# Slab 2's three-way bf16 split moved from the first pipeline step into the prologue, with the matching load order and step guards

A Trainium2 kernel in raw Bass, reviewed for correctness before it was run.

## The reference

~~~python
import numpy as np
import jax
import jax.numpy as jnp
def _softmax(x, axis=-1):
    return jax.nn.softmax(x, axis=axis)
def _gelu(x):
    return jax.nn.gelu(x, approximate=True)
def _silu(x):
    return jax.nn.silu(x)
def _sigmoid(x):
    return jax.nn.sigmoid(x)
def _layernorm(x, axis=-1, eps=1e-05):
    m = jnp.mean(x, axis=axis, keepdims=True)
    v = jnp.var(x, axis=axis, keepdims=True)
    return (x - m) / jnp.sqrt(v + eps)
def _scatter_add(tgt, idx, src, axis=0):
    return tgt.at[idx].add(src)
def _segment_sum(src, seg, n):
    return jax.ops.segment_sum(src, seg, n)
kernel_name = 'mk_rec_standalone_d1_rec_r8_ae1014'
def setup_inputs(seed: int=0):
    np.random.seed(seed)
    _w = jnp.asarray
    def _rec_inputs():
        import jax
        import jax.numpy as jnp
        _rk = jax.random.key(seed)
        r_x0 = -0.000520686 + 1.00062 * jax.random.normal(jax.random.fold_in(_rk, 1), (2048, 32, 32), jnp.float32)
        return r_x0
    r_x0 = _rec_inputs()
    def _L0_rec_setup():
        import jax, jax.numpy as jnp
        import numpy as np
        B, M, D = (256, 32, 32)
        H1, H2 = (128, 64)
        def _cin_layer(x0, x, kernel):
            m = x0.shape[1]
            h_prev = x.shape[1]
            W = kernel.reshape(m, h_prev, kernel.shape[1])
            return jnp.einsum('bmd,bhd,mho->bod', x0, x, W)
        key = jax.random.key(seed)
        ks = jax.random.split(key, 5)
        x0 = jax.random.normal(ks[0], (B, M, D), dtype=jnp.float32)
        k1 = jax.random.normal(ks[1], (M * M, M), dtype=jnp.float32) * 0.05
        k2 = jax.random.normal(ks[2], (M * M, H1), dtype=jnp.float32) * 0.05
        k3 = jax.random.normal(ks[3], (M * H1, H2), dtype=jnp.float32) * 0.05
        kf = jax.random.normal(ks[4], (M + H1 + H2, 1), dtype=jnp.float32) * 0.05
        return {'x0': x0, 'k1': k1, 'k2': k2, 'k3': k3, 'kf': kf}
    _L0_rec_all = _L0_rec_setup()
    _L0_rec_in = {k: v for k, v in _L0_rec_all.items() if k in ('k1', 'k2', 'k3', 'kf')}
    del _L0_rec_all
    return {'r_x0': r_x0, 'L0_rec_k1': _L0_rec_in['k1'], 'L0_rec_k2': _L0_rec_in['k2'], 'L0_rec_k3': _L0_rec_in['k3'], 'L0_rec_kf': _L0_rec_in['kf']}
def reference(r_x0, L0_rec_k1, L0_rec_k2, L0_rec_k3, L0_rec_kf):
    import jax
    import jax.numpy as jnp
    def _L0_rec_ref(x0, k1, k2, k3, kf):
        import jax, jax.numpy as jnp
        import numpy as np
        B, M, D = (256, 32, 32)
        H1, H2 = (128, 64)
        def _cin_layer(x0, x, kernel):
            m = x0.shape[1]
            h_prev = x.shape[1]
            W = kernel.reshape(m, h_prev, kernel.shape[1])
            return jnp.einsum('bmd,bhd,mho->bod', x0, x, W)
        x = x0
        finals = []
        for k in (k1, k2, k3):
            x = _cin_layer(x0, x, k)
            finals.append(jnp.sum(x, axis=-1))
        finals = jnp.concatenate(finals, axis=-1)
        logit = finals @ kf
        return logit
    y = _L0_rec_ref(r_x0, L0_rec_k1, L0_rec_k2, L0_rec_k3, L0_rec_kf)
    return y
_drawn_inputs = setup_inputs
def setup_inputs(seed=0):
    import zlib
    import numpy as np
    out = dict(_drawn_inputs(seed))
    spreads = {}
    factors = {}
    for name, (base, spread) in spreads.items():
        noise = np.random.default_rng([zlib.crc32(name.encode()), seed]).standard_normal(out[name].shape)
        drawn = base * np.exp(spread * noise) if base else spread * noise
        out[name] = jnp.asarray(drawn.astype(out[name].dtype))
    for name, factor in factors.items():
        out[name] = (out[name] * factor).astype(out[name].dtype)
    return out
~~~

## The kernel before

This version passed the check below.

~~~python
from contextlib import ExitStack
import numpy as np
import concourse.bass as bass
from concourse import mybir
F32 = mybir.dt.float32
BF16 = mybir.dt.bfloat16
ALU = mybir.AluOpType
ACT = mybir.ActivationFunctionType
AX = mybir.AxisListType
B, M, D = 2048, 32, 32
H1, H2 = 128, 64
G = M
Q = 4
P = Q * M
CHUNK = 512
CHUNKS = 4
SLAB = CHUNKS * CHUNK
SLABS = B * D // SLAB
PAIR = SLAB // 2
BCH = CHUNK // D
WRAP = 2 * M
NBUF = 4
PARTS = 3
K3_PARTS = 4
ZERO, A, B_, C = (0, 0), (9, 2), (6, 6), (7, 8)
UV, UW, VW, WW = range(4)
TILES = 4
FIRST = {UV: (ZERO, A), UW: (ZERO, B_), VW: (A, C), WW: (B_, C)}
SECOND = {UW: (ZERO, C), VW: (A, B_)}
HALFWAY = slice((Q - 1) * M, P)
def index(pair, q, i):
    return tuple((i + first + step * q) % M for first, step in pair)
def rows_of_tables():
    orders = [[index(FIRST[t], q, i) for q in range(Q) for i in range(M)] for t in range(TILES)]
    rows = [[a * M + c for a, c in o] for o in orders] + [[c * M + a for a, c in o] for o in orders]
    return np.array(rows + [[(p % M) * (M + 1) for p in range(P)]])
def selections():
    pick = np.zeros((M, Q, M), np.float32)
    fold = np.zeros((Q, M, M), np.float32)
    home, fix = {}, np.zeros((P, 2, 2, P), np.float32)
    for q in range(Q):
        for i in range(M):
            for m in index((B_, C), q, i):
                pick[m, q, i] += 1
                fold[q, i, m] += 1
            for n, t in enumerate((UV, WW)):
                home[frozenset(index(FIRST[t], q, i))] = (n, q * M + i)
    for source, t in enumerate((UW, VW)):
        for q in range(Q):
            for i in range(M):
                n, row = home[frozenset(index(SECOND[t], q, i))]
                fix[q * M + i, n, source, row] += 1
    return (np.tile(pick.reshape(M, P), (CHUNKS, 1)),
            np.concatenate([fix.reshape(P, 4 * P), fold.reshape(P, M)], axis=1))
def last_of(kf3):
    kz = np.zeros((P, 3 * M), np.float32)
    kz[0:H2, M] = kz[H2:, M + 1] = kf3
    kz[:, 2 * M:] = np.tile(np.eye(M, dtype=np.float32), (Q, 1))
    return kz
def wait(engine, semaphore, value):
    if not isinstance(value, int) or value > 0:
        engine.wait_ge(semaphore, value)
def cin_kernel(nc, u_rows, v_rows, x_chunks, k1g, k2t, k3p, kz, kf, pick, fixes, out, t_tab):
    with ExitStack() as ctx:
        def sb(name, shape, dt=F32):
            return ctx.enter_context(nc.sbuf_tensor(name, shape, dt))
        def pb(name, shape):
            return ctx.enter_context(nc.psum_tensor(name, shape, F32))
        def sem(name):
            return ctx.enter_context(nc.semaphore(name))
        us = [sb(f"u_{n}", [P, SLAB]) for n in range(NBUF)]
        vs = [sb(f"v_{n}", [P, SLAB]) for n in range(NBUF)]
        xc = [sb(f"xc_{n}", [P, CHUNK]) for n in range(NBUF)]
        split = [sb(f"split_{p}", [P, PARTS, CHUNK], BF16) for p in range(2)]
        low = [sb(f"low_{p}", [P, CHUNK]) for p in range(2)]
        feat = [sb(f"feat_{p}", [P, SLAB]) for p in range(2)]
        prod = [sb(f"prod_{p}", [P, TILES, SLAB]) for p in range(2)]
        ysb = [sb(f"ysb_{p}", [P, CHUNK]) for p in range(2)]
        xy = [sb(f"xy_{p}", [P, CHUNK]) for p in range(2)]
        k3s = us[NBUF - 1][:].rearrange("p (k h) -> p k h", h=H1)
        k2s = vs[NBUF - 1][:, 0:M * G]
        kzs = sb("kzs", [P, 3 * M])
        vts = sb("vts", [P, H1])
        idle = sb("idle", [P, CHUNK], BF16)
        vk = sb("vk", [H1, M + 1])
        ts = sb("ts", [M + 1, M * G])
        k1s = sb("k1s", [P, 2 * TILES + 1, G])
        tl = sb("tl", [P, TILES, G])
        tr = sb("tr", [P, TILES, G])
        td = sb("td", [M, G])
        w = sb("w", [P, TILES, 2 * G])
        wf = sb("wf", [P, G])
        kf1 = sb("kf1", [P, 1])
        pick32 = sb("pick32", [P, P])
        picks = sb("picks", [P, P], BF16)
        fixs = sb("fixs", [P, 4 * P + M])
        ones = sb("ones", [P, CHUNKS])
        sums = sb("sums", [P, SLABS * BCH])
        result = sb("result", [CHUNKS, SLABS * BCH])
        acc = [[pb(f"acc_{p}_{h}", [P, CHUNK]) for h in range(2)] for p in range(2)]
        rot = pb("rot", [P, SLAB])
        vt_ps, v_ps = acc[0][1][:, 0:H1], acc[1][1][:, 0:M]
        t_ps = [acc[0][1][2 * M * n:2 * M * n + M + 1, :] for n in range(2)]
        fixes_ps = [acc[1][h][:, 0:2 * G].rearrange("p (n g) -> p n g", g=G) for h in range(2)]
        fold_ps = [acc[1][0][2 * M:3 * M, 2 * G:3 * G], acc[1][1][0:M, 2 * G:3 * G]]
        k2_in, kf2_in, kf1_in = (sem(n) for n in ("k2_in", "kf2_in", "kf1_in"))
        kz_in, k3_in = sem("kz_in"), [sem(f"k3_in{n}") for n in range(K3_PARTS)]
        pick_in, fix_in, k1_in = sem("pick_in"), sem("fix_in"), sem("k1_in")
        first_in = [sem(f"first_in{half}") for half in range(2)]
        uv_in = [sem(f"uv_in{n}") for n in range(NBUF)]
        xc_in = [sem(f"xc_in{n}") for n in range(NBUF)]
        feat_in = [sem(f"feat_in{p}") for p in range(2)]
        t_out, t_first_in, t_last_in, td_in, lin_in = (
            sem(n) for n in ("t_out", "t_first_in", "t_last_in", "td_in", "lin_in"))
        stored = sem("stored")
        cleared, idle_ready, ones_ready = sem("cleared"), sem("idle_ready"), sem("ones_ready")
        vt_ready, vts_ready, v_done, v_ready = (sem(n) for n in ("vt_ready", "vts_ready", "v_done", "v_ready"))
        t_ready, ts_ready = sem("t_ready"), sem("ts_ready")
        w_ready = [sem(f"w_ready{h}") for h in range(2)]
        fix_ready = [sem(f"fix_ready{h}") for h in range(2)]
        fixed = [sem(f"fixed{h}") for h in range(2)]
        fold_ready = [sem(f"fold_ready{h}") for h in range(2)]
        wf_ready = [sem(f"wf_ready{h}") for h in range(2)]
        picks_ready = sem("picks_ready")
        high_ready, mid_ready = sem("high_ready"), sem("mid_ready")
        low_ready, split_ready = sem("low_ready"), sem("split_ready")
        rot_ready = sem("rot_ready")
        uv_ready = sem("uv_ready")
        squares_ready = sem("squares_ready")
        products_ready = sem("products_ready")
        feat_ready = sem("feat_ready")
        acc_ready = sem("acc_ready")
        y_ready = sem("y_ready")
        xy_ready = sem("xy_ready")
        sums_ready = sem("sums_ready")
        logits_ready, result_ready = sem("logits_ready"), [sem(f"result_ready{n}") for n in range(2)]
        block = ctx.enter_context(nc.Block())
        def rows_of(x, s, rows, columns, first=0, width=None):
            return bass.AP(tensor=x.tensor, offset=s * (P * columns) + first,
                           ap=[[columns, rows], [1, width or columns]])
        def table(left, right):
            (a, da), (c, dc) = left, right
            return bass.AP(tensor=t_tab.tensor, offset=(a * WRAP + c) * G,
                           ap=[[(da * WRAP + dc) * G, Q], [(WRAP + 1) * G, M], [1, G]])
        def store_t(engine, copy):
            engine.dma_start(whole[copy * M:(copy + 1) * M, :].rearrange("p (copy n) -> p copy n", copy=2),
                             ts[0:M, :].rearrange("p (one n) -> p one n", one=1).to_broadcast([M, 2, M * G])
                             ).then_inc(t_out, 16)
        def pair(n):
            return slice(n * PAIR, (n + 1) * PAIR)
        def chunk(c):
            return slice(c * CHUNK, (c + 1) * CHUNK)
        def quad(c):
            return slice(c * M, (c + 1) * M)
        whole = t_tab.rearrange("p m g -> p (m g)")
        K3_COUNT = M // 2 // K3_PARTS
        LOGIT_PARTS = [(0, SLABS - 1), (SLABS - 1, SLABS)]
        @block.sync
        def _(sp):
            def load_xc(s, n):
                sp.dma_start(xc[n][:], rows_of(x_chunks, s, P, CHUNK)).then_inc(xc_in[n], 16)
            def load(s, n):
                sp.dma_start(us[n][:], rows_of(u_rows, s, P, SLAB)).then_inc(uv_in[n], 16)
                sp.dma_start(vs[n][:], rows_of(v_rows, s, P, SLAB)).then_inc(uv_in[n], 16)
            for n in range(K3_PARTS):
                ks = slice(n * K3_COUNT, (n + 1) * K3_COUNT)
                sp.dma_start(k3s[:, ks, :], k3p[:, ks, :]).then_inc(k3_in[n], 16)
            sp.dma_start(k2s, k2t).then_inc(k2_in, 16)
            load_xc(0, 0)
            sp.dma_start(k1s[:], k1g).then_inc(k1_in, 16)
            for r, x in ((us, u_rows), (vs, v_rows)):
                sp.dma_start(r[0][:, pair(1)], rows_of(x, 0, P, SLAB, PAIR, PAIR)).then_inc(first_in[1], 16)
            sp.dma_start(fixs[:], fixes).then_inc(fix_in, 16)
            load_xc(1, 1)
            for r, x in ((us, u_rows), (vs, v_rows)):
                sp.dma_start(r[0][:, pair(0)], rows_of(x, 0, P, SLAB, 0, PAIR)).then_inc(first_in[0], 16)
            sp.wait_ge(ts_ready, 2)
            store_t(sp, 0)
            sp.wait_ge(t_out, 32)
            sp.dma_start(tl[:, UW, :], table(*FIRST[UW])).then_inc(t_first_in, 16)
            sp.dma_start(tr[:, UW, :], table(*FIRST[UW][::-1])).then_inc(t_first_in, 16)
            sp.dma_start(tl[:, WW, :], table(*FIRST[WW])).then_inc(t_last_in, 16)
            sp.dma_start(tr[:, WW, :], table(*FIRST[WW][::-1])).then_inc(t_last_in, 16)
            load(1, 1)
            for s in range(2, NBUF):
                load_xc(s, s)
                load(s, s)
            def fetch(s, n):
                sp.wait_ge(split_ready, s - NBUF + 1)
                load_xc(s, n)
                read = 4 * (s - NBUF + 1)
                sp.wait_ge(uv_ready, read)
                sp.wait_ge(products_ready, read)
                sp.wait_ge(feat_ready, s - NBUF + 1)
                load(s, n)
            for n in range(NBUF):
                fetch(NBUF + n, n)
            with sp.Fori(2, SLABS // NBUF) as it:
                for n in range(NBUF):
                    fetch(NBUF * it + n, n)
            for n, (s0, s1) in enumerate(LOGIT_PARTS):
                sp.wait_ge(result_ready[n], 1)
                sp.dma_start(bass.AP(tensor=out.tensor, offset=s0 * CHUNKS * BCH,
                                     ap=[[BCH, CHUNKS], [CHUNKS * BCH, s1 - s0], [1, BCH]]),
                             result[:, s0 * BCH:s1 * BCH].rearrange("c (s n) -> c s n", n=BCH)).then_inc(stored, 16)
            sp.wait_ge(stored, 32)
        @block.scalar
        def _(act):
            def square_w(s, p, n):
                nc.scalar.activation(prod[p][:, WW, pair(n)], rot[:, pair(n)], ACT.Square).then_inc(squares_ready, 1)
            def square_fields(s, p, n):
                wait(act, acc_ready, s - 1)
                nc.scalar.activation(feat[p][:], us[n][:], ACT.Square).then_inc(feat_ready, 1)
            def place_fields(s, p):
                fields = bass.AP(tensor=u_rows.tensor, offset=s * (P * SLAB), ap=[[SLAB, M], [1, SLAB]])
                act.wait_ge(feat_ready, s + 1)
                act.dma_start(feat[p][quad(1), :], fields).then_inc(feat_in[p], 16)
            def split_high(s, p, n):
                wait(act, rot_ready, s - 1)
                nc.scalar.activation(split[p][:, 0, :], xc[n][:], ACT.Copy).then_inc(high_ready, 1)
            def split_mid(s, p):
                act.wait_ge(low_ready, s + 1)
                nc.scalar.activation(split[p][:, 1, :], low[p][:], ACT.Copy).then_inc(mid_ready, 1)
            def take_y(s, p):
                act.wait_ge(acc_ready, s + 1)
                wait(act, xy_ready, s - 1)
                nc.scalar.activation(ysb[p][:], acc[p][1][:], ACT.Identity, bias=kf1[:]).then_inc(y_ready, 1)
            act.dma_start(kzs[:], kz).then_inc(kz_in, 16)
            act.dma_start(vk[:, M:M + 1], kf[M:M + H1, :]).then_inc(kf2_in, 16)
            act.dma_start(kf1[:], bass.AP(tensor=kf.tensor, offset=0, ap=[[0, CHUNKS], [1, M], [1, 1]])
                          ).then_inc(kf1_in, 16)
            act.dma_start(pick32[:], pick).then_inc(pick_in, 16)
            act.wait_ge(xc_in[0], 16)
            split_high(0, 0, 0)
            split_mid(0, 0)
            act.wait_ge(t_ready, 1)
            nc.scalar.copy(ts[:, CHUNK:], t_ps[1]).then_inc(ts_ready, 1)
            act.wait_ge(ts_ready, 2)
            store_t(act, 1)
            act.wait_ge(rot_ready, 1)
            square_w(0, 0, 0)
            act.wait_ge(xc_in[1], 16)
            split_high(1, 1, 1)
            act.wait_ge(t_out, 32)
            act.dma_start(tl[:, VW, :], table(*FIRST[VW])).then_inc(t_first_in, 16)
            act.dma_start(tr[:, VW, :], table(*FIRST[VW][::-1])).then_inc(t_first_in, 16)
            act.wait_ge(products_ready, 2)
            square_w(0, 0, 1)
            split_mid(1, 1)
            act.dma_start(tl[:, UV, :], table(*FIRST[UV])).then_inc(t_last_in, 16)
            act.dma_start(tr[:, UV, :], table(*FIRST[UV][::-1])).then_inc(t_last_in, 16)
            act.wait_ge(cleared, 1)
            act.dma_start(wf[quad(1), :], ts[M:M + 1, :]).then_inc(lin_in, 16)
            for half in range(2):
                act.wait_ge(first_in[half], 32)
            square_fields(0, 0, 0)
            place_fields(0, 0)
            act.wait_ge(kf1_in, 16)
            def step(it, n):
                s = NBUF * it + n
                p, q = n % 2, (n + 1) % 2
                if not isinstance(s, int) or s >= 1:
                    take_y(s - 1, q)
                if not isinstance(s, int) or s + 1 < SLABS:
                    act.wait_ge(rot_ready, s + 2)
                    wait(act, acc_ready, s)
                    square_w(s + 1, q, 0)
                    m, turn = (n + 1) % NBUF, it + (n + 1) // NBUF
                    wait(act, uv_in[m], 32 * turn + (32 if m else 0))
                    if not isinstance(s, int) or s + 2 < SLABS:
                        after = (n + 2) % NBUF
                        act.wait_ge(xc_in[after], 16 * (it + (n + 2) // NBUF + 1))
                        split_high(s + 2, p, after)
                    square_fields(s + 1, q, m)
                    act.wait_ge(products_ready, 4 * (s + 1) + 2)
                    square_w(s + 1, q, 1)
                    place_fields(s + 1, q)
                    if not isinstance(s, int) or s + 2 < SLABS:
                        split_mid(s + 2, p)
            for n in range(NBUF):
                step(0, n)
            with act.Fori(1, SLABS // NBUF - 1) as it:
                for n in range(NBUF):
                    step(it, n)
            for n in range(NBUF):
                step(SLABS // NBUF - 1, n)
            take_y(SLABS - 1, (SLABS - 1) % 2)
            s0, s1 = LOGIT_PARTS[0]
            act.wait_ge(logits_ready, 1)
            nc.scalar.copy(result[:, s0 * BCH:s1 * BCH], rot[0:CHUNKS, s0 * BCH:s1 * BCH]).then_inc(result_ready[0], 1)
        @block.gpsimd
        def _(pool):
            def multiply_uv(p, n, half):
                nc.gpsimd.tensor_tensor(prod[p][:, UV, pair(half)], us[n][:, pair(half)], vs[n][:, pair(half)],
                                        ALU.mult).then_inc(uv_ready, 2)
            def split_rest(s, p, n):
                pool.wait_ge(high_ready, s + 1)
                nc.gpsimd.tensor_tensor(low[p][:], xc[n][:], split[p][:, 0, :], ALU.subtract).then_inc(low_ready, 1)
                pool.wait_ge(mid_ready, s + 1)
                nc.gpsimd.tensor_tensor(split[p][:, 2, :], low[p][:], split[p][:, 1, :], ALU.subtract
                                        ).then_inc(split_ready, 1)
            pool.wait_ge(k1_in, 16)
            nc.gpsimd.tensor_tensor(w[:, :, 0:G], k1s[:, 0:TILES, :], k1s[:, TILES:2 * TILES, :], ALU.add
                                    ).then_inc(w_ready[0], 1)
            pool.wait_ge(first_in[1], 32)
            multiply_uv(0, 0, 1)
            pool.wait_ge(first_in[0], 32)
            multiply_uv(0, 0, 0)
            pool.wait_ge(t_out, 32)
            pool.dma_start(td[:], bass.AP(tensor=t_tab.tensor, offset=0,
                                          ap=[[(WRAP + 1) * G, M], [1, G]])).then_inc(td_in, 16)
            pool.wait_ge(wf_ready[1], 1)
            def step(it, n):
                s = NBUF * it + n
                if isinstance(s, int) and s + 1 == SLABS:
                    return
                m, turn = (n + 1) % NBUF, it + (n + 1) // NBUF
                wait(pool, uv_in[m], 32 * turn + (32 if m else 0))
                wait(pool, acc_ready, s)
                for half in range(2):
                    multiply_uv((n + 1) % 2, m, half)
                if not isinstance(s, int) or s + 2 < SLABS:
                    split_rest(s + 2, n % 2, (n + 2) % NBUF)
            for n in range(NBUF):
                step(0, n)
            with pool.Fori(1, SLABS // NBUF - 1) as it:
                for n in range(NBUF):
                    step(it, n)
            for n in range(NBUF):
                step(SLABS // NBUF - 1, n)
        @block.vector
        def _(dve):
            nc.vector.memset(idle[:], 0.0).then_inc(idle_ready, 1)
            nc.vector.memset(wf[:], 0.0).then_inc(cleared, 1)
            nc.vector.memset(ones[:], 0.0).then_inc(ones_ready, 1)
            dve.wait_ge(ones_ready, 1)
            for c in range(CHUNKS):
                nc.vector.memset(ones[quad(c), c:c + 1], 1.0).then_inc(ones_ready, 1)
            dve.wait_ge(vt_ready, 1)
            nc.vector.tensor_copy(vts[:], vt_ps).then_inc(vts_ready, 1)
            dve.wait_ge(v_done, 1)
            nc.vector.tensor_copy(vk[:, 0:M], v_ps).then_inc(v_ready, 1)
            def split_low(s):
                dve.wait_ge(high_ready, s + 1)
                nc.vector.tensor_tensor(low[s][:], xc[s][:], split[s][:, 0, :], ALU.subtract).then_inc(low_ready, 1)
            def split_last(s):
                dve.wait_ge(mid_ready, s + 1)
                nc.vector.tensor_tensor(split[s][:, 2, :], low[s][:], split[s][:, 1, :], ALU.subtract
                                        ).then_inc(split_ready, 1)
            def columns(h):
                return slice(h * G, (h + 1) * G)
            def add_tables(h, tiles, left, right):
                nc.vector.tensor_tensor(w[:, tiles, columns(h)], left, right, ALU.add).then_inc(w_ready[h], 1)
            def halve(h, left, count):
                dve.wait_ge(w_ready[h], count)
                nc.vector.tensor_copy(w[HALFWAY, VW, columns(h)], left).then_inc(w_ready[h], 1)
            def subtract_fixes(h, count):
                dve.wait_ge(w_ready[h], count)
                dve.wait_ge(fix_ready[h], 2)
                for n, t in enumerate((UV, WW)):
                    nc.vector.tensor_tensor(w[:, t, columns(h)], w[:, t, columns(h)], fixes_ps[h][:, n, :],
                                            ALU.subtract).then_inc(fixed[h], 1)
                dve.wait_ge(fixed[h], 2)
                nc.vector.tensor_scalar(w[:, WW, columns(h)], w[:, WW, columns(h)], 0.5, None, ALU.mult
                                        ).then_inc(fixed[h], 1)
            def fold_squares(h, rows, given):
                dve.wait_ge(fold_ready[h], 1)
                dve.wait_ge(cleared, 1)
                nc.vector.tensor_tensor(wf[rows, :], given, fold_ps[h], ALU.subtract).then_inc(wf_ready[h], 1)
            def multiply_w(s, p, n, halves=(1, 0)):
                for half in halves:
                    if isinstance(s, int) and s == 0:
                        dve.wait_ge(first_in[half], 32)
                    if half == 0:
                        dve.wait_ge(squares_ready, 2 * s + 1)
                    for t, r in ((UW, us), (VW, vs)):
                        nc.vector.tensor_tensor(prod[p][:, t, pair(half)], rot[:, pair(half)], r[n][:, pair(half)],
                                                ALU.mult).then_inc(products_ready, 1)
            def multiply_xy(s, p):
                dve.wait_ge(y_ready, s + 1)
                wait(dve, sums_ready, s - 1)
                nc.vector.tensor_tensor(xy[p][:], acc[p][0][:], ysb[p][:], ALU.mult).then_inc(xy_ready, 1)
                dve.wait_ge(xy_ready, s + 1)
                nc.vector.tensor_reduce(sums[:, bass.ds(s * BCH, BCH)], xy[p][:].rearrange("p (b d) -> p b d", d=D),
                                        AX.X, ALU.add).then_inc(sums_ready, 1)
            split_low(0)
            dve.wait_ge(t_ready, 1)
            nc.vector.tensor_copy(ts[:, 0:CHUNK], t_ps[0]).then_inc(ts_ready, 1)
            split_last(0)
            dve.wait_ge(pick_in, 16)
            nc.vector.tensor_copy(picks[:], pick32[:]).then_inc(picks_ready, 1)
            halve(0, k1s[HALFWAY, VW, :], 1)
            dve.wait_ge(rot_ready, 1)
            multiply_w(0, 0, 0, (1,))
            subtract_fixes(0, 2)
            split_low(1)
            fold_squares(0, quad(2), k1s[quad(2), 2 * TILES, :])
            multiply_w(0, 0, 0, (0,))
            split_last(1)
            dve.wait_ge(t_first_in, 16 * 4)
            add_tables(1, slice(UW, VW + 1), tl[:, UW:VW + 1, :], tr[:, UW:VW + 1, :])
            halve(1, tl[HALFWAY, VW, :], 1)
            dve.wait_ge(t_last_in, 16 * 4)
            for t in (UV, WW):
                add_tables(1, t, tl[:, t, :], tr[:, t, :])
            subtract_fixes(1, 4)
            dve.wait_ge(td_in, 16)
            fold_squares(1, quad(0), td[:])
            def step(it, n):
                s = NBUF * it + n
                p, q = n % 2, (n + 1) % 2
                if not isinstance(s, int) or s >= 1:
                    multiply_xy(s - 1, q)
                if not isinstance(s, int) or s + 1 < SLABS:
                    dve.wait_ge(rot_ready, s + 2)
                    m, turn = (n + 1) % NBUF, it + (n + 1) // NBUF
                    wait(dve, uv_in[m], 32 * turn + (32 if m else 0))
                    multiply_w(s + 1, q, m)
            for n in range(NBUF):
                step(0, n)
            with dve.Fori(1, SLABS // NBUF - 1) as it:
                for n in range(NBUF):
                    step(it, n)
            for n in range(NBUF):
                step(SLABS // NBUF - 1, n)
            multiply_xy(SLABS - 1, (SLABS - 1) % 2)
            s0, s1 = LOGIT_PARTS[1]
            dve.wait_ge(logits_ready, 2)
            nc.vector.tensor_copy(result[:, s0 * BCH:s1 * BCH], rot[0:CHUNKS, CHUNK:CHUNK + (s1 - s0) * BCH]
                                  ).then_inc(result_ready[1], 1)
        @block.tensor
        def _(pe):
            def rotate(p):
                for part in range(PARTS):
                    for c in range(CHUNKS):
                        mm = nc.tensor.matmul(rot[:, chunk(c)], picks[quad(c), :], split[p][quad(c), part, :],
                                              start=(part == 0), stop=(part == PARTS - 1))
                mm.then_inc(rot_ready, 1)
            def contract(s, h, p, tiles, first, count=None):
                for t in tiles:
                    if t == UV:
                        pe.wait_ge(uv_ready, 4 * s + 4)
                    elif t == WW:
                        pe.wait_ge(squares_ready, 2 * s + 2)
                    else:
                        pe.wait_ge(products_ready, 4 * s + (3 if t == UW else 4))
                    if h == 1 and t == VW and count is not None:
                        pe.wait_ge(feat_ready, s + 1)
                        pe.wait_ge(feat_in[p], count)
                    for c in range(CHUNKS):
                        nc.tensor.matmul(acc[p][h][quad(c), :], w[:, t, h * G:(h + 1) * G], prod[p][:, t, chunk(c)],
                                         start=(t == first), stop=False, skip_group_check=True)
            def features(p):
                for h, rows in ((0, slice(2 * M, 4 * M)), (1, slice(0, 2 * M))):
                    for c in range(CHUNKS):
                        mm = nc.tensor.matmul(acc[p][h][quad(c), :], wf[rows, :], feat[p][rows, chunk(c)], start=False,
                                              stop=True, skip_group_check=True)
                mm.then_inc(acc_ready, 1)
            def fixes_of(h):
                for n in range(2):
                    for source, t in enumerate((UW, VW)):
                        at = (2 * n + source) * P
                        mm = nc.tensor.matmul(fixes_ps[h][:, n, :], fixs[:, at:at + P], w[:, t, h * G:(h + 1) * G],
                                              start=(source == 0), stop=(source == 1))
                    mm.then_inc(fix_ready[h], 1)
            def fold(h):
                pe.wait_ge(fixed[h], 3)
                nc.tensor.matmul(fold_ps[h], fixs[:, 4 * P:], w[:, WW, h * G:(h + 1) * G], start=True, stop=True
                                 ).then_inc(fold_ready[h], 1)
            def logits(n):
                s0, s1 = LOGIT_PARTS[n]
                nc.tensor.matmul(rot[0:CHUNKS, n * CHUNK:n * CHUNK + (s1 - s0) * BCH], ones[:],
                                 sums[:, s0 * BCH:s1 * BCH], start=True, stop=True).then_inc(logits_ready, 1)
            def keep_clock_up(bank, times):
                with pe.Fori(0, times):
                    for _ in range(4):
                        nc.tensor.matmul(bank[:], idle[:, 0:P], idle[:], start=True, stop=True)
            pe.wait_ge(idle_ready, 1)
            keep_clock_up(acc[0][0], 2)
            pe.wait_ge(kz_in, 16)
            for n in range(K3_PARTS):
                pe.wait_ge(k3_in[n], 16)
                for j in range(K3_COUNT):
                    k = n * K3_COUNT + j
                    mm = nc.tensor.matmul(vt_ps[quad(j), :], kzs[:, M - 2 * k:2 * M - 2 * k], k3s[:, k, :],
                                          start=(n == 0), stop=(n == K3_PARTS - 1), skip_group_check=True)
            mm.then_inc(vt_ready, 1)
            pe.wait_ge(vts_ready, 1)
            nc.tensor.matmul(v_ps, vts[:], kzs[:, 2 * M:], start=True, stop=True).then_inc(v_done, 1)
            pe.wait_ge(v_ready, 1)
            pe.wait_ge(kf2_in, 16)
            pe.wait_ge(k2_in, 16)
            for n in range(2):
                mm = nc.tensor.matmul(t_ps[n], vk[:], k2s[:, n * CHUNK:(n + 1) * CHUNK], start=True, stop=True)
            mm.then_inc(t_ready, 1)
            pe.wait_ge(picks_ready, 1)
            pe.wait_ge(split_ready, 1)
            rotate(0)
            pe.wait_ge(w_ready[0], 2)
            pe.wait_ge(fix_in, 16)
            fixes_of(0)
            pe.wait_ge(ts_ready, 2)
            keep_clock_up(acc[0][1], 2)
            fold(0)
            contract(0, 0, 0, (WW, UV), WW)
            pe.wait_ge(split_ready, 2)
            pe.wait_ge(products_ready, 4)
            rotate(1)
            contract(0, 0, 0, (UW, VW), WW)
            pe.wait_ge(w_ready[1], 2)
            fixes_of(1)
            contract(0, 1, 0, (UW, VW), UW)
            fold(1)
            contract(0, 1, 0, (UV, WW), UW)
            pe.wait_ge(feat_ready, 1)
            pe.wait_ge(feat_in[0], 16)
            for h in range(2):
                pe.wait_ge(wf_ready[h], 1)
            pe.wait_ge(lin_in, 16)
            features(0)
            def step(it, n):
                s = NBUF * it + n
                p = n % 2
                if not isinstance(s, int) or s + 1 < SLABS:
                    pe.wait_ge(split_ready, s + 2)
                    pe.wait_ge(products_ready, 4 * s + 4)
                    pe.wait_ge(squares_ready, 2 * s + 2)
                    rotate((n + 1) % 2)
                wait(pe, xy_ready, s - 1)
                for h in range(2):
                    contract(s, h, p, (UV, WW, UW, VW), UV, 32 * it + 16 * (n // 2 + 1))
                features(p)
            for n in range(1, NBUF):
                step(0, n)
            with pe.Fori(1, SLABS // NBUF - 1) as it:
                for n in range(NBUF):
                    step(it, n)
            for n in range(NBUF):
                step(SLABS // NBUF - 1, n)
            pe.wait_ge(ones_ready, 1 + CHUNKS)
            pe.wait_ge(sums_ready, SLABS - 1)
            logits(0)
            pe.wait_ge(sums_ready, SLABS)
            logits(1)
def kernel(r_x0, L0_rec_k1, L0_rec_k2, L0_rec_k3, L0_rec_kf):
    import concourse.bacc as bacc
    from concourse.bass_utils import run_bass_kernel_spmd
    x = np.asarray(r_x0).transpose(1, 0, 2).reshape(M, SLABS, SLAB).transpose(1, 0, 2)
    pick, fixes = selections()
    def shifted(shift):
        first, step = shift
        return np.ascontiguousarray(x[:, [(i + first + step * q) % M for q in range(Q) for i in range(M)]])
    arrays = {
        "u_rows": shifted(ZERO),
        "v_rows": shifted(A),
        "x_chunks": np.ascontiguousarray(x.reshape(SLABS, M, CHUNKS, CHUNK).transpose(0, 2, 1, 3)),
        "k1g": np.ascontiguousarray(np.asarray(L0_rec_k1)[rows_of_tables()].transpose(1, 0, 2)),
        "k2t": np.ascontiguousarray(np.asarray(L0_rec_k2).T),
        "k3p": np.ascontiguousarray(np.asarray(L0_rec_k3).reshape(M // 2, 2, H1, H2).transpose(1, 3, 0, 2)
                                    ).reshape(P, M // 2, H1),
        "kz": last_of(np.asarray(L0_rec_kf)[M + H1:, 0]),
        "kf": np.ascontiguousarray(L0_rec_kf),
        "pick": pick,
        "fixes": fixes,
    }
    nc = bacc.Bacc("TRN2", target_bir_lowering=False, num_devices=1)
    ins = [nc.dram_tensor(n, a.shape, mybir.dt.from_np(a.dtype), kind="ExternalInput").ap()
           for n, a in arrays.items()]
    out = nc.dram_tensor("logit", (B, 1), F32, kind="ExternalOutput").ap()
    t_tab = nc.dram_tensor("t_tab", (WRAP, WRAP, G), F32, kind="Internal").ap()
    cin_kernel(nc, *ins, out, t_tab)
    return run_bass_kernel_spmd(nc, [arrays], core_ids=[0]).results[0]["logit"]
~~~

## The change

The change takes the three-way bf16 split of slab 2 out of step 0 and runs it during the prologue, while the tables for the second layer are still being gathered. SyncE loads `xc[2]` ahead of the large slab-1 loads. ScalarE issues `split_high(2, 0, 2)` and `split_mid(2, 0)` around the first field squares, and GpSimd runs `split_rest(2, 0, 2)` before it waits for the folded weights. The steps then start their own splitting at `s = 1`, so step 0 has less work ahead of the rotation of slab 2.

~~~diff
--- before.py
+++ after.py
@@ -180,12 +180,13 @@
             sp.dma_start(tl[:, UW, :], table(*FIRST[UW])).then_inc(t_first_in, 16)
             sp.dma_start(tr[:, UW, :], table(*FIRST[UW][::-1])).then_inc(t_first_in, 16)
             sp.dma_start(tl[:, WW, :], table(*FIRST[WW])).then_inc(t_last_in, 16)
             sp.dma_start(tr[:, WW, :], table(*FIRST[WW][::-1])).then_inc(t_last_in, 16)
+            load_xc(2, 2)
             load(1, 1)
-            for s in range(2, NBUF):
-                load_xc(s, s)
-                load(s, s)
+            load(2, 2)
+            load_xc(3, 3)
+            load(3, 3)
             def fetch(s, n):
                 sp.wait_ge(split_ready, s - NBUF + 1)
                 load_xc(s, n)
                 read = 4 * (s - NBUF + 1)
@@ -252,10 +253,13 @@
             act.wait_ge(cleared, 1)
             act.dma_start(wf[quad(1), :], ts[M:M + 1, :]).then_inc(lin_in, 16)
             for half in range(2):
                 act.wait_ge(first_in[half], 32)
+            act.wait_ge(xc_in[2], 16)
+            split_high(2, 0, 2)
             square_fields(0, 0, 0)
             place_fields(0, 0)
+            split_mid(2, 0)
             act.wait_ge(kf1_in, 16)
             def step(it, n):
                 s = NBUF * it + n
                 p, q = n % 2, (n + 1) % 2
@@ -266,17 +270,17 @@
                     wait(act, acc_ready, s)
                     square_w(s + 1, q, 0)
                     m, turn = (n + 1) % NBUF, it + (n + 1) // NBUF
                     wait(act, uv_in[m], 32 * turn + (32 if m else 0))
-                    if not isinstance(s, int) or s + 2 < SLABS:
+                    if not isinstance(s, int) or 1 <= s < SLABS - 2:
                         after = (n + 2) % NBUF
                         act.wait_ge(xc_in[after], 16 * (it + (n + 2) // NBUF + 1))
                         split_high(s + 2, p, after)
                     square_fields(s + 1, q, m)
                     act.wait_ge(products_ready, 4 * (s + 1) + 2)
                     square_w(s + 1, q, 1)
                     place_fields(s + 1, q)
-                    if not isinstance(s, int) or s + 2 < SLABS:
+                    if not isinstance(s, int) or 1 <= s < SLABS - 2:
                         split_mid(s + 2, p)
             for n in range(NBUF):
                 step(0, n)
             with act.Fori(1, SLABS // NBUF - 1) as it:
@@ -308,8 +312,9 @@
             multiply_uv(0, 0, 0)
             pool.wait_ge(t_out, 32)
             pool.dma_start(td[:], bass.AP(tensor=t_tab.tensor, offset=0,
                                           ap=[[(WRAP + 1) * G, M], [1, G]])).then_inc(td_in, 16)
+            split_rest(2, 0, 2)
             pool.wait_ge(wf_ready[1], 1)
             def step(it, n):
                 s = NBUF * it + n
                 if isinstance(s, int) and s + 1 == SLABS:
@@ -318,9 +323,9 @@
                 wait(pool, uv_in[m], 32 * turn + (32 if m else 0))
                 wait(pool, acc_ready, s)
                 for half in range(2):
                     multiply_uv((n + 1) % 2, m, half)
-                if not isinstance(s, int) or s + 2 < SLABS:
+                if not isinstance(s, int) or 1 <= s < SLABS - 2:
                     split_rest(s + 2, n % 2, (n + 2) % NBUF)
             for n in range(NBUF):
                 step(0, n)
             with pool.Fori(1, SLABS // NBUF - 1) as it:
~~~

## The check

The check is the build for the chip, then a run in the instruction-level simulator with its race detector on. The run must end, and the outputs must be finite and agree with the reference within bounds. The ways it can end:

A. it passes
B. a data race: two accesses to the same memory (SBUF, PSUM or DRAM) that nothing orders, a PSUM bank conflict among them
C. a semaphore race: a wait that different increments can meet, or an increment or clear that is not ordered with a wait and can change what the wait sees
D. deadlock or hang: instructions wait on each other for ever, whether the build finds the cycle, the simulator stops, or the run times out
E. NaN or inf turns up in an output or on the way
F. wrong values: finite, but they differ from the reference by more than the check allows
G. a read of memory that was never written or still holds another tile's data, or an access out of bounds
H. the build refuses the kernel: no space, an operand or instruction that the hardware rules do not allow, or a check of the builder such as low-precision accumulation
I. the chip stops the program with an error

## The review, before the run

**Counts.** `SLABS` is 32. The new guard `1 <= s < SLABS - 2` splits slabs 3 to 31 in the steps, and the prologue covers 0, 1 and 2. `high_ready`, `low_ready`, `mid_ready` and `split_ready` therefore still end at 32. The `xc_in` waits hold: 16 for `xc[2]` in the prologue, 16 for `xc[3]` at s=1, 32 for `xc[0]` at s=2, and 32 for `xc[2]` at s=4.

**Deadlock.** ScalarE now waits for `xc_in[2]`. SyncE issues that load after `t_out` reaches 32, and ScalarE has already issued its own `store_t(act, 1)` by then. `split_mid(2, 0)` needs `low_ready` 3, which needs GpSimd. Beyond its earlier waits for input loads, GpSimd needs only `t_out` and `high_ready` 3. No cycle.

**Buffers `split[0]` and `low[0]`.** `split_high(2)` waits `rot_ready >= 1`, so `rotate(0)` has finished reading `split[0]`. That rotation waited for `split_ready` 1, so `split_last(0)` has also finished with `low[0]` and `split[0]`. GpSimd inherits this through `pool.wait_ge(high_ready, s + 1)`. Safe.

**`xc[2]`.** GpSimd reads it without its own DMA wait, but ScalarE waited before raising `high_ready` to 3. Safe. The early loads into `us[3]` and `vs[3]`, which hold k3 and k2, still follow `ts_ready`. Safe.

**`low_ready` has two producers.** VectorE raises it for slabs 0 and 1, GpSimd from slab 2. ScalarE runs `split_mid(1, 1)`, which waits `low_ready >= 2`, before `split_high(2)`. GpSimd's increment waits for `high_ready` 3, so it follows both VectorE increments. Ordered.

**`split_ready` also has two producers, and deserves the least trust.** VectorE raises it in `split_last(0)` and `split_last(1)`; GpSimd raises it at the end of `split_rest(2)`. Before the change, GpSimd first passed `pool.wait_ge(wf_ready[1], 1)`. VectorE raises that in `fold_squares(1, ...)`, which follows `split_last(1)` in its program. That wait made GpSimd's increment the third. The new call stands above it.

What GpSimd now waits for, beyond its earlier waits for input loads, is `t_out` 32, `high_ready` 3 and `mid_ready` 3. The two split semaphores come from ScalarE, whose path from `split_mid(1, 1)` to `split_mid(2, 0)` waits on `cleared`, `first_in`, `xc_in[2]`, `rot_ready` 1, `feat_ready` 1 and `low_ready` 3. None requires `split_last(1)`. Knowing `low_ready >= 2` proves only that `split_low(1)` has finished. After that, VectorE still has `fold_squares(0, ...)` with its `fold_ready[0]` wait, then `multiply_w(0, 0, 0, (0,))` with its `squares_ready` wait, and only then `split_last(1)`.

So `split_ready` can go from 1 to 2 by GpSimd's slab-2 increment as well as by VectorE's slab-1 increment. TensorE's `pe.wait_ge(split_ready, 2)` guards `rotate(1)`, which reads `split[1][:, 2, :]`, the part `split_last(1)` writes. The companion wait `products_ready` 4 does not help: those products come before `split_last(1)` on VectorE. SyncE's `fetch(5, 1)` also waits for 2; its overwrite of `xc[1]` is protected by `split_low(1)`, but its wait is ambiguous too.

In likely timing VectorE wins. GpSimd's last subtract comes after an `xc[2]` load, a 2048-column square and a further ScalarE copy. The values would then probably be right, but nothing in the program enforces the order, and a race detector judges the order. If GpSimd won, the same fault could show as an unordered read of `split[1]`.

**Numerics, shapes, PSUM.** The arithmetic, tile shapes and bank uses are unchanged, and the split operations keep their engines.

Chances: A 11%, B 10%, C 74%, D 1%, E 1%, F 1%, G 1%, H 1%, I 0%.

Forecast: C

## The result

The version failed with a semaphore race.

~~~text
SemaphoreRace: Pool (I-515) increments semaphore 152:split_ready from 2 to 3 and is not ordered after PE (I-982)'s wait for it >= 2, which can be met by DVE (I-669) (incremented it to 2) and also by this update: on hardware the wait may pass after either.
~~~

## The repair

A later version passed the same check. Against the failing version:

~~~diff
--- before.py
+++ after.py
@@ -124,6 +124,7 @@
         picks_ready = sem("picks_ready")
         high_ready, mid_ready = sem("high_ready"), sem("mid_ready")
         low_ready, split_ready = sem("low_ready"), sem("split_ready")
+        first_split = sem("first_split")
         rot_ready = sem("rot_ready")
         uv_ready = sem("uv_ready")
         squares_ready = sem("squares_ready")
@@ -187,7 +188,10 @@
             load_xc(3, 3)
             load(3, 3)
             def fetch(s, n):
-                sp.wait_ge(split_ready, s - NBUF + 1)
+                if isinstance(s, int) and s < NBUF + 2:
+                    sp.wait_ge(first_split, s - NBUF + 1)
+                else:
+                    sp.wait_ge(split_ready, s - NBUF - 1)
                 load_xc(s, n)
                 read = 4 * (s - NBUF + 1)
                 sp.wait_ge(uv_ready, read)
@@ -351,7 +355,7 @@
             def split_last(s):
                 dve.wait_ge(mid_ready, s + 1)
                 nc.vector.tensor_tensor(split[s][:, 2, :], low[s][:], split[s][:, 1, :], ALU.subtract
-                                        ).then_inc(split_ready, 1)
+                                        ).then_inc(first_split, 1)
             def columns(h):
                 return slice(h * G, (h + 1) * G)
             def add_tables(h, tiles, left, right):
@@ -499,7 +503,7 @@
                 mm = nc.tensor.matmul(t_ps[n], vk[:], k2s[:, n * CHUNK:(n + 1) * CHUNK], start=True, stop=True)
             mm.then_inc(t_ready, 1)
             pe.wait_ge(picks_ready, 1)
-            pe.wait_ge(split_ready, 1)
+            pe.wait_ge(first_split, 1)
             rotate(0)
             pe.wait_ge(w_ready[0], 2)
             pe.wait_ge(fix_in, 16)
@@ -508,7 +512,7 @@
             keep_clock_up(acc[0][1], 2)
             fold(0)
             contract(0, 0, 0, (WW, UV), WW)
-            pe.wait_ge(split_ready, 2)
+            pe.wait_ge(first_split, 2)
             pe.wait_ge(products_ready, 4)
             rotate(1)
             contract(0, 0, 0, (UW, VW), WW)
@@ -527,7 +531,7 @@
                 s = NBUF * it + n
                 p = n % 2
                 if not isinstance(s, int) or s + 1 < SLABS:
-                    pe.wait_ge(split_ready, s + 2)
+                    pe.wait_ge(split_ready, s)
                     pe.wait_ge(products_ready, 4 * s + 4)
                     pe.wait_ge(squares_ready, 2 * s + 2)
                     rotate((n + 1) % 2)
~~~

## Which parts matter

Each of these was run through the same check:

- the repair without its part at lines 190 to 190 (from `sp.wait_ge(split_ready, s - NBUF + 1)`) of the failing version: passed the check
- the repair without its part at lines 354 to 354 (from `).then_inc(split_ready, 1)`) of the failing version: deadlocked ("DeadlockException: Deadlock detected! / simulate(): machine quiescent with 33 timeline(s) still parked — deadlock: /   core 0 I-221: parked on SemWait { wait: SyncWait { sync_type: semaphore, id: 154, ant_name: Some("rot_ready"), wait_mode: sem_ge_imm, wait_value: Some(1), wait_reg: None }, receive_overhead_ns: 8 }")
- the repair without its part at lines 502 to 502 (from `pe.wait_ge(split_ready, 1)`) of the failing version: deadlocked ("DeadlockException: Deadlock detected! / simulate(): machine quiescent with 33 timeline(s) still parked — deadlock: /   core 0 I-221: parked on SemWait { wait: SyncWait { sync_type: semaphore, id: 154, ant_name: Some("rot_ready"), wait_mode: sem_ge_imm, wait_value: Some(1), wait_reg: None }, receive_overhead_ns: 8 }")
- the repair without its part at lines 511 to 511 (from `pe.wait_ge(split_ready, 2)`) of the failing version: deadlocked ("DeadlockException: Deadlock detected! / simulate(): machine quiescent with 11 timeline(s) still parked — deadlock: /   core 0 I-247: parked on SemWait { wait: SyncWait { sync_type: semaphore, id: 154, ant_name: Some("rot_ready"), wait_mode: sem_ge_imm, wait_value: Some(2), wait_reg: None }, receive_overhead_ns: 8 }")
- the repair without its part at lines 530 to 530 (from `pe.wait_ge(split_ready, s + 2)`) of the failing version: deadlocked ("DeadlockException: Deadlock detected! / simulate(): machine quiescent with 7 timeline(s) still parked — deadlock: /   core 0 I-1051: parked on SemWait { wait: SyncWait { sync_type: semaphore, id: 152, ant_name: Some("split_ready"), wait_mode: sem_ge_imm, wait_value: Some(3), wait_reg: None }, receive_overhead_ns: 12 }")
- only the part of the repair at lines 127 to 127 (from `rot_ready = sem("rot_ready")`) of the failing version: failed with a semaphore race, as before

## Why

**The fault.** `split_ready` is raised by two engines. VectorE raises it for slabs 0 and 1 in `split_last`, and GpSimd raises it from slab 2 onward in `split_rest`. TensorE takes a count of 2 to mean that slab 1's split is complete: `pe.wait_ge(split_ready, 2)` stands before `rotate(1)`, which reads the part that `split_last(1)` writes.

Before the change, GpSimd's first increment came after `pool.wait_ge(wf_ready[1], 1)`. VectorE raises that in `fold_squares(1, quad(0), td[:])`, later in its program than `split_last(1)`. That fold also waits for `fold_ready[1]`, which TensorE raises in `fold(1)`, after its wait for 2. So GpSimd's increment followed both VectorE's second increment and TensorE's wait.

The change put `split_rest(2, 0, 2)` above that wait. Beyond GpSimd's earlier waits for input loads, it now needs only `t_out` at 32, `high_ready` at 3 and `mid_ready` at 3. ScalarE's path to the last two passes `low_ready` 2, which proves `split_low(1)` and not `split_last(1)`. Between those two, VectorE still runs `fold_squares(0, ...)` and `multiply_w(0, 0, 0, (0,))`.

In the simulated run VectorE brought the count to 2 and GpSimd took it "from 2 to 3". Nothing orders that increment after TensorE's wait. Had GpSimd been earlier, its increment would have been the one from 1 to 2. Only one TensorE wait on this semaphore has the value 2, so the message identifies it.

**The repair.** VectorE's two increments go to a new `first_split`, and `split_ready` keeps GpSimd alone. Each count now grows in one engine's program order, so a value names one slab. This cures the fault. Slab 2 may still finish before slab 1, but no wait can mistake one for the other.

The runs of parts show what each line does:

- Declaring `first_split` alone leaves the race.
- Without the change in `split_last`, nobody raises `first_split`. TensorE parks before `rotate(0)`, and `rot_ready` never reaches 1.
- Without the first TensorE change, its wait for `split_ready` 1 stands before `rotate(0)`. GpSimd's first increment needs `high_ready` 3, and ScalarE's `act.wait_ge(rot_ready, 1)` stands before `split_high(2, 0, 2)`. The three wait in a ring.
- Without the second, TensorE waits for `split_ready` 2 before `rotate(1)`. GpSimd has raised it once and then stands at `wf_ready[1]`, which needs TensorE's later `fold(1)`.
- Without the change in the TensorE step, the wait at s = 1 is for 3. GpSimd's third increment, for slab 4, stands behind `wait(pool, acc_ready, s)` at s = 2. TensorE raises `acc_ready` to 2 in `features`, after that same wait.

Those three TensorE edits and the one in `split_last` therefore go together.

The `fetch` edit is not needed: the repair passed without it. The old value then asks for GpSimd's count s - 3, meaning that slab s - 2 is split, where s - 4 would do. The edit keeps the refills from waiting two slabs longer than necessary.

**Not settled.** Moving `split_rest(2, 0, 2)` back below the `wf_ready[1]` wait should also remove the race, at the cost of the overlap (not run). The message covers only TensorE's wait. Whether SyncE's wait for 2 in `fetch(5, 1)` would have been reported too is not shown.

## On a chip

The hazard is real on a chip: if GpSimd's increment arrives before VectorE's second, TensorE can multiply by `split[1][:, 2, :]` before it is written, and the rotation of slab 1 would then be wrong. This rests on the code and on the Trainium skill's architecture overview, which says engines run in parallel and synchronise only through semaphores. How often that order would occur on a chip is not shown; in the simulator VectorE came first.

## The review in hindsight

The review forecast C and named the semaphore, both producers and the wait that failed. The deciding step was to ask what had ordered GpSimd's first increment before the change. It found `pool.wait_ge(wf_ready[1], 1)` and saw that "The new call stands above it." It then followed ScalarE's path and showed that `low_ready >= 2` proves only `split_low(1)`. It also closed the tempting escape by noting that the companion wait on `products_ready` 4 is met before `split_last(1)`.

One link was left out. The old wait also placed GpSimd's increment after TensorE's own wait, through `fold(1)` and `fold_ready[1]`, and that is the relation the tool reports. The review argued only from the order of the two increments. Its remark that SyncE's wait is "ambiguous too" is confirmed by no run.

## What to carry to other kernels

When work moves above a wait, list every semaphore that work increments, and check whether the wait was what kept those increments behind another engine's. A count that two engines raise in equal steps, short of their total, identifies a particular event only while something orders their increments. Giving each producer its own semaphore removed the ambiguity here, but every waiter on the old count must then be checked again: leaving out any one of the three TensorE edits deadlocked, while the stricter old count in `fetch` still passed the check.
